# A change to a kernel

A Trainium2 kernel in Tile for eight cores. Each change is traced through the code before it is run; then its result is given, and at the end why.

## The inputs

From the reference program:

~~~python
kernel_name = 'mk_flamingo_gated_d1_seqx_r4_3ae2ac'
~~~

The reference program's inputs, by name, type and shape, before any split over the cores:

~~~text
x: bfloat16 [8, 512, 256]
ctx_1024: bfloat16 [8, 512, 256]
g_xattn: bfloat16 [1]
g_ffn: bfloat16 [1]
L0_xattn_Wq: bfloat16 [256, 256]
L0_xattn_bq: bfloat16 [256]
L0_xattn_Wk: bfloat16 [256, 256]
L0_xattn_bk: bfloat16 [256]
L0_xattn_Wv: bfloat16 [256, 256]
L0_xattn_bv: bfloat16 [256]
L0_xattn_Wo: bfloat16 [256, 256]
L0_xattn_bo: bfloat16 [256]
L0_ffn_clip_x: bfloat16 [1]
L0_ffn_clip_down: bfloat16 [1]
L0_ffn_w_gate: bfloat16 [704, 256]
L0_ffn_w_up: bfloat16 [704, 256]
L0_ffn_w_down: bfloat16 [256, 704]
~~~

## The kernel

This version passes the check below.

~~~python
import contextlib
import ml_dtypes
import numpy as np
import concourse.bass as bass
import concourse.tile as tile
from concourse import mybir
from concourse.libnrt import CoreAddress, get_dma_mask_from_physical, logical_to_physical_core_id
F32 = mybir.dt.float32
BF16 = mybir.dt.bfloat16
F16 = mybir.dt.float16
ALU = mybir.AluOpType
ACT = mybir.ActivationFunctionType
AX = mybir.AxisListType
ENG = mybir.EngineType
MAGIC = 12582912.0
C16 = 1536.0
ALL = ("core_a", "core_b", "hbm")
GRP = [list(range(8))]
def input_shard_spec():
    return {"x": (None, ALL, None), "ctx_1024": (None, ALL, None)}
def kernel(tc, ins, outs):
    nc = tc.nc
    out = outs[0]
    x, ctx = ins["x"], ins["ctx_1024"]
    V, S, G, T = nc.vector, nc.scalar, nc.gpsimd, nc.tensor
    cm = np.zeros((128, 132), np.float32)
    p = np.arange(128)
    cm[:, :128] = np.eye(128)
    cm[:, 128] = (p % 32) < 16
    cm[:, 129] = (p % 32) >= 16
    cm[:, 130] = -cm[:, 129]
    cdram = nc.inline_tensor(cm)
    bdram = nc.inline_tensor(np.eye(128).astype(ml_dtypes.bfloat16))
    es = contextlib.ExitStack()
    with es:
        cp = es.enter_context(tc.sbuf_pool(name="const", bufs=1))
        wp = es.enter_context(tc.sbuf_pool(name="work", bufs=1))
        ps = es.enter_context(tc.psum_pool(name="ps", bufs=1))
        cx = cp.tile([128, 4, 256], BF16, name="cx")
        xt = cp.tile([128, 4, 256], BF16, name="xt")
        identb = cp.tile([128, 128], BF16, name="identb")
        cst = cp.tile([128, 132], F32, name="cst")
        w_sb = {n: cp.tile([128, 2, 256], BF16, name="w" + n) for n in ("Wq", "Wk", "Wv", "Wo")}
        def ld_w(eng, n):
            eng.dma_start(out=w_sb[n][:], in_=ins["L0_xattn_" + n][:, :].rearrange("(c p) n -> p c n", p=128))
        nc.sync.dma_start(out=cx[:], in_=ctx[:, :, :].flatten().rearrange("(t p d) -> p t d", p=128, d=256))
        nc.scalar.dma_start(out=identb[:], in_=bdram[:])
        ld_w(nc.sync, "Wk")
        nc.sync.dma_start(out=xt[:], in_=x[:, :, :].flatten().rearrange("(t p d) -> p t d", p=128, d=256))
        nc.sync.dma_start(out=cst[:], in_=cdram[:])
        ld_w(nc.sync, "Wq")
        ld_w(nc.sync, "Wv")
        wgu = cp.tile([128, 2, 6, 256], BF16, name="wgu")
        wd = cp.tile([128, 2, 704], BF16, name="wd")
        for i, n in enumerate(("L0_ffn_w_gate", "L0_ffn_w_up")):
            nc.sync.dma_start(out=wgu[:, i, 0:5, :], in_=ins[n][0:640, :].rearrange("(c p) d -> p c d", p=128))
            nc.sync.dma_start(out=wgu[0:64, i, 5, :], in_=ins[n][640:704, :])
        nc.sync.dma_start(out=wd[:], in_=ins["L0_ffn_w_down"][:, :].rearrange("(c p) i -> p c i", p=128))
        ld_w(nc.sync, "Wo")
        bq3 = cp.tile([1, 3, 256], BF16, name="bq3")
        nc.scalar.dma_start(out=bq3[:, 1, :], in_=ins["L0_xattn_bk"][:].unsqueeze(0))
        nc.scalar.dma_start(out=bq3[:, 0, :], in_=ins["L0_xattn_bq"][:].unsqueeze(0))
        bo = cp.tile([128, 256], BF16, name="bo")
        sc4 = cp.tile([128, 4], BF16, name="sc4")
        identf = cst[:, :128]
        identh = cp.tile([128, 128], F16, name="identh")
        one1 = cp.tile([1, 64], BF16, name="one1")
        ones16 = cp.tile([128, 1], F16, name="ones16")
        negc = cp.tile([128, 1], F32, name="negc")
        mhalf = cp.tile([128, 4], F32, name="mhalf")
        c16 = cp.tile([128, 1], F32, name="c16")
        dummy = cp.tile([128, 1], F32, name="dummy")
        Qbd = wp.tile([128, 4, 8, 4, 64], F16, name="Qbd")
        wkd = cp.tile([128, 2, 16, 2, 16], BF16, name="wkd")
        wqd = cp.tile([128, 2, 16, 2, 16], BF16, name="wqd")
        bqkd = cp.tile([1, 2, 16, 2, 16], BF16, name="bqkd")
        bqkf = cp.tile([128, 2, 4], F32, name="bqkf")
        front = wp.tile([128, 8192], F16, name="front", tag="E3")
        mKA = front[:, 0:1024].rearrange("p (i k q b) -> p i k q b", i=16, k=2, q=4)
        mKB = front[:, 1024:2048].rearrange("p (i k q b) -> p i k q b", i=16, k=2, q=4)
        xnT = front[:, 2048:4096].rearrange("p (a c t) -> p a c t", a=2, c=2)
        mV = front[0:64, 4096:6144].rearrange("p (b d) -> p b d", b=8)
        KA = wp.tile([128, 8, 16, 2, 4, 8], F16, name="KA")
        KB = wp.tile([128, 8, 16, 2, 4, 8], F16, name="KB")
        Vs = wp.tile([128, 4, 8, 256], F16, name="Vs")
        def dup_w(dst, n, eng):
            for d in range(2):
                eng.tensor_copy(out=dst[:, :, :, d, :], in_=w_sb[n][:].rearrange("p c (h d) -> p c h d", d=16))
        def ln_stats(src, nm):
            st = wp.tile([128, 4, 6], F32, name="st" + nm)
            mv = wp.tile([128, 4, 2], F32, name="mv" + nm)
            ve = wp.tile([128, 4], F32, name="ve" + nm)
            rs = wp.tile([128, 4], F32, name="rs" + nm)
            def one(t):
                V.bn_stats(out=st[:, t, :], in_=src[:, t, :])
                V.bn_aggr(out=mv[:, t, :], in_=st[:, t, :])
                V.tensor_scalar(out=ve[:, t:t + 1], in0=mv[:, t, 1:2], scalar1=1e-5, scalar2=None, op0=ALU.add)
                G.tensor_tensor(out=rs[:, t:t + 1], in0=ve[:, t:t + 1], in1=mhalf[:, t:t + 1], op=ALU.pow)
            return mv, rs, one
        with tc.manual_schedule(engines={ENG.PE, ENG.Activation, ENG.DVE, ENG.Pool}):
            wz = cp.tile([128, 512], BF16, name="wz")
            def warm(n):
                pw = ps.tile([128, 512], F32, name="pw", tag="m", bufs=4)
                for _ in range(n):
                    T.matmul(pw[:], lhsT=wz[:, 0:128], rhs=wz[:], start=True, stop=True)
            V.memset(wz[:], 0.0)
            G.memset(negc[:], -3.0)
            G.memset(one1[:], 1.0)
            G.memset(ones16[:], 1.0)
            S.activation(out=dummy[:], in_=negc[:], func=ACT.Exp)
            V.memset(Qbd[:, 0:3], 0.0)
            nc.gpsimd.dma_start(out=bq3[:, 2, :], in_=ins["L0_xattn_bv"][:].unsqueeze(0))
            for i, n in enumerate(("g_xattn", "g_ffn", "L0_ffn_clip_x", "L0_ffn_clip_down")):
                nc.gpsimd.dma_start(out=sc4[:, i:i + 1], in_=ins[n][:].partition_broadcast(128))
            nc.gpsimd.dma_start(out=bo[:], in_=ins["L0_xattn_bo"][:].partition_broadcast(128))
            G.memset(mhalf[:], -0.5)
            G.memset(Qbd[:, 3], 0.0)
            G.memset(c16[:], C16)
            warm(7)
            cT = wp.tile([128, 2, 512], BF16, name="cT")
            ptc = []
            for dc in range(2):
                pt = ps.tile([128, 512], BF16, name="ptc", tag="m", bufs=4)
                for t in range(4):
                    T.transpose(pt[:, t * 128:(t + 1) * 128], cx[:, t, dc * 128:(dc + 1) * 128], identb[:])
                ptc.append(pt)
            dup_w(wkd, "Wk", V)
            S.copy(out=cT[:, 0], in_=ptc[0][:])
            V.tensor_copy(out=cT[:, 1], in_=ptc[1][:])
            for d in range(2):
                V.tensor_copy(out=bqkd[:, :, :, d, :], in_=bq3[:, 0:2].rearrange("p c (h d) -> p c h d", d=16))
            pb0 = ps.tile([128, 2, 4], F32, name="pb0", tag="sc", bufs=2)
            for i in range(2):
                for qd in range(4):
                    T.matmul(pb0[:, i, qd:qd + 1], lhsT=bqkd[:, i, qd * 4:qd * 4 + 4].rearrange("p a b c -> p (a b c)"), rhs=one1[:, 0:1], start=True, stop=True)
            V.tensor_copy(out=bqkf[:], in_=pb0[:])
            st1 = wp.tile([128, 4, 6], F32, name="st1")
            mv = wp.tile([128, 4, 2], F32, name="mv1")
            ve1 = wp.tile([128, 4], F32, name="ve1")
            rs = wp.tile([128, 4], F32, name="rs1")
            for t in range(4):
                V.bn_stats(out=st1[:, t, :], in_=xt[:, t, :])
            for t in range(4):
                V.bn_aggr(out=mv[:, t, :], in_=st1[:, t, :])
            V.tensor_scalar(out=ve1[:], in0=mv[:, :, 1], scalar1=1e-5, scalar2=None, op0=ALU.add)
            for t in range(4):
                G.tensor_tensor(out=rs[:, t:t + 1], in0=ve1[:, t:t + 1], in1=mhalf[:, t:t + 1], op=ALU.pow)
            bqs = cp.tile([128, 4], F32, name="bqs")
            for qd in range(4):
                pk = ps.tile([128, 8, 2, 2, 16], F32, name="pk", tag="m", bufs=4)
                for dc in range(2):
                    T.matmul(pk[:], lhsT=wkd[:, dc, qd * 4:qd * 4 + 4].rearrange("p a b c -> p (a b c)"), rhs=cT[:, dc, :], start=dc == 0, stop=dc == 1)
                for kp, m_ in enumerate((mKA, mKB)):
                    S.activation(out=m_[:, :, :, qd, :].rearrange("p i k b -> p b k i"), in_=pk[:, :, kp], func=ACT.Identity, bias=bqkf[:, 1, qd:qd + 1])
            V.tensor_scalar(out=bqs[:], in0=bqkf[:, 0, :], scalar1=0.25, scalar2=None, op0=ALU.mult)
            ccm = tc.collective(replica_groups=GRP, shared_outs=[KA[:], KB[:], Vs[:]], sems=3)
            cc = ccm.__enter__()
            flat = "p r i k q b -> p r (i k q b)"
            for K_, m_, sem in ((KA, mKA, cc.sems[0]), (KB, mKB, cc.sems[1])):
                inc = cc.remote_dma_broadcast_einops(K_[:].rearrange(flat), m_.rearrange("p i k q b -> p (i k q b)"), remote_sem=sem, repeat="R p f -> S p R f")
                cc.wait_inc(sem, inc, acquire=[K_[:]])
            xn = wp.tile([128, 4, 256], F32, name="xn")
            for t in range(4):
                V.tensor_scalar(out=xn[:, t, :], in0=xt[:, t, :], scalar1=mv[:, t, 0:1], scalar2=rs[:, t:t + 1],
                                op0=ALU.subtract, op1=ALU.mult)
            dup_w(wqd, "Wq", G)
            warm(3)
            pts = [ps.tile([128, 512], F32, name="pt", tag="m", bufs=4) for dc in range(2)]
            for t in range(4):
                for dc in range(2):
                    T.transpose(pts[dc][:, t * 128:(t + 1) * 128], xn[:, t, dc * 128:(dc + 1) * 128], identf)
            for dc in range(2):
                S.copy(out=xnT[:, 0, dc, :], in_=pts[dc][:])
                V.tensor_tensor(out=xnT[:, 1, dc, :], in0=pts[dc][:], in1=xnT[:, 0, dc, :], op=ALU.subtract)
            warm(2)
            V.tensor_copy(out=identh[:], in_=identf)
            th = cp.tile([128, 4], F32, name="th")
            S.activation(out=th[:, 0:2], in_=sc4[:, 0:2], func=ACT.Tanh)
            S.activation(out=th[:, 2:4], in_=sc4[:, 2:4], func=ACT.Tanh, scale=0.5)
            pqs = []
            for qd in range(4):
                pq = ps.tile([128, 512], F32, name="pq", tag="m", bufs=4)
                n = 0
                for hl in range(2):
                    for dc in range(2):
                        T.matmul(pq[:], lhsT=wqd[:, dc, qd * 4:qd * 4 + 4].rearrange("p a b c -> p (a b c)"), rhs=xnT[:, hl, dc, :], start=n == 0, stop=n == 3)
                        n += 1
                pqs.append(pq)
            def q1(qd):
                qh = front[:, 6144 + 512 * (qd % 2):6656 + 512 * (qd % 2)]
                tq_ = wp.tile([128, 512], F32, name="qt", tag="qf", bufs=2)
                S.activation(out=qh, in_=pqs[qd][:], func=ACT.Identity, scale=0.25, bias=bqs[:, qd:qd + 1])
                G.tensor_scalar(out=tq_[:], in0=qh, scalar1=cst[:, 130:131], scalar2=bqs[:, qd:qd + 1], op0=ALU.mult, op1=ALU.add)
                return tq_
            def q2(qd, tq_):
                qs = front[:, 7168 + 512 * (qd % 2):7680 + 512 * (qd % 2)]
                V.scalar_tensor_tensor(out=qs, in0=pqs[qd][:], scalar=0.25, in1=tq_[:], op0=ALU.mult, op1=ALU.add)
                for hh in range(4):
                    o = Qbd[32 * hh:32 * hh + 32, qd, :, hh, :]
                    i_ = qs[32 * hh:32 * hh + 32, :].rearrange("p (b q) -> p b q", b=8)
                    if hh == 3:
                        S.copy(out=o, in_=i_)
                    else:
                        (G if hh == 2 else V).tensor_copy(out=o, in_=i_)
            t0_ = q1(0)
            t1_ = q1(1)
            q2(0, t0_)
            t0_ = q1(2)
            q2(1, t1_)
            t1_ = q1(3)
            q2(2, t0_)
            q2(3, t1_)
            def vproj(b):
                pv = ps.tile([64, 256], F32, name="pv", tag="m", bufs=4)
                for dc in range(2):
                    T.matmul(pv[:], lhsT=cT[:, dc, b * 64:b * 64 + 64], rhs=w_sb["Wv"][:, dc, :], start=dc == 0, stop=False)
                T.matmul(pv[:], lhsT=one1[:], rhs=bq3[:, 2, :], start=False, stop=True)
                V.tensor_copy(out=mV[:, b, :], in_=pv[:])
            def vsend():
                inc = 0
                for kc in range(4):
                    inc += cc.remote_dma_broadcast_einops(Vs[:, kc].rearrange("p b d -> p (b d)"), mV[kc * 16:kc * 16 + 16].rearrange("p b d -> p (b d)"),
                                                          remote_sem=cc.sems[2], repeat="R p f -> S (R p) f")
                cc.wait_inc(cc.sems[2], inc, acquire=[Vs[:]])
                ccm.__exit__(None, None, None)
            sg = cp.tile([128, 2], F32, name="sg")
            V.tensor_scalar(out=sg[:], in0=th[:, 2:4], scalar1=1.0, scalar2=0.5 / 127.0, op0=ALU.add, op1=ALU.mult)
            def kview(kc, qd, b):
                return (KA, KB)[kc // 2][:, :, :, kc % 2, qd, b].rearrange("p r i -> p (r i)")
            E = [wp.tile([128, 8, 1024], F16, name=f"E{kc}") for kc in range(4)]
            rr = wp.tile([128, 4, 64], F32, name="rr")
            rb = wp.tile([128, 4, 1, 64], F16, name="rb")
            am = wp.tile([128, 14], F32, name="am")
            ainv = wp.tile([128, 14], F32, name="ainv")
            wo_par = cp.tile([128, 2, 2, 256], BF16, name="wo_par")
            xb = wp.tile([128, 4, 256], F32, name="xb")
            pS = {}
            def scores(s):
                kc, b = divmod(s, 8)
                pe = ps.tile([128, 1024], F32, name="pe", tag="sc", bufs=2)
                for qd in range(4):
                    if s == 0:
                        warm(4 if qd < 2 else 3)
                    T.matmul(pe[:, qd * 256:(qd + 1) * 256], lhsT=kview(kc, qd, b),
                             rhs=Qbd[:, qd, b].rearrange("p a q -> p (a q)"), start=True, stop=True)
                S.activation(out=E[kc][:, b], in_=pe[:], func=ACT.Exp, bias=negc[:])
            def pre(eng, kc, b):
                pp = wp.tile([128, 1024], F16, name="pp", bufs=2)
                eng.tensor_tensor(out=pp[:], in0=E[kc][:, b], in1=E[kc][:, b + 1], op=ALU.add)
                return pp[:]
            def sums(kc, src, first=False, last=False):
                if first:
                    pS[kc] = ps.tile([128, 64], F32, name="pS", tag="m", bufs=4)
                for g in range(16):
                    T.matmul(pS[kc][:], lhsT=identh[:], rhs=src[:, g * 64:(g + 1) * 64], start=first and g == 0, stop=last and g == 15)
            def recips(kc):
                V.reciprocal(out=rr[:, kc], in_=pS[kc][:])
                V.tensor_scalar(out=rb[:, kc, 0, :], in0=rr[:, kc], scalar1=512.0, scalar2=None, op0=ALU.mult)
            def mult(eng, kc, b):
                ev = E[kc][:, b].rearrange("p (g q) -> p g q", q=64)
                eng.tensor_tensor(out=ev, in0=ev, in1=rb[:, kc].to_broadcast([128, 16, 64]), op=ALU.mult)
            okh = wp.tile([128, 4, 64], F16, name="okh")
            bad = wp.tile([1, 1], mybir.dt.int32, name="bad")
            def guard(k0, k1):
                V.tensor_scalar(out=okh[:, k0:k1], in0=rr[:, k0:k1], scalar1=1.0 / 6.0e4, scalar2=None, op0=ALU.is_ge)
                V.scalar_tensor_tensor(out=okh[:, k0:k1], in0=rr[:, k0:k1], scalar=50.0, in1=okh[:, k0:k1], op0=ALU.is_le, op1=ALU.mult)
            def wquant(i, c):
                if i < 2:
                    tq = wp.tile([128, 256], F16, name="tq", bufs=2)
                    src, sc = wgu[:, i, c, :], ainv[:, i * 6 + c:i * 6 + c + 1]
                else:
                    tq = wp.tile([128, 704], F16, name="tq2")
                    src, sc = wd[:, c, :], ainv[:, 12 + c:13 + c]
                G.tensor_scalar(out=tq[:], in0=src, scalar1=sc, scalar2=C16, op0=ALU.mult, op1=ALU.add)
                G.tensor_scalar(out=src, in0=tq[:], scalar1=1.0, scalar2=-C16, op0=ALU.mult, op1=ALU.add)
            def xbias(t):
                if t == 0:
                    G.tensor_scalar(out=xb[:, 3, :], in0=bo[:], scalar1=th[:, 0:1], scalar2=None, op0=ALU.mult)
                G.tensor_tensor(out=xb[:, t, :], in0=xb[:, 3, :], in1=xt[:, t, :], op=ALU.add)
            wjobs = [("x", 0), ("x", 1), ("x", 2), ("x", 3)] + [(i, c) for i in range(2) for c in range(6)] + [(2, 0), (2, 1)]
            pend = {}
            for s in range(32):
                kc, b = divmod(s, 8)
                scores(s)
                if s in (0, 1, 2, 3, 4, 7, 11, 12):
                    vproj((0, 1, 2, 3, 4, 7, 11, 12).index(s))
                if kc < 3:
                    if b == 5:
                        sums(kc, pend[kc, 0], first=True)
                    elif b == 6:
                        sums(kc, pend[kc, 2])
                else:
                    if b == 4:
                        sums(3, E[3][:, 0], first=True)
                    elif b == 5:
                        sums(3, E[3][:, 1])
                    elif b == 6:
                        sums(3, pend[3, 2])
                    elif b == 7:
                        sums(3, E[3][:, 4])
                        sums(3, E[3][:, 5])
                if kc and b == 0:
                    sums(kc - 1, pend[kc - 1, 4])
                elif kc and b == 1:
                    sums(kc - 1, E[kc - 1][:, 6])
                elif kc and b == 2:
                    sums(kc - 1, E[kc - 1][:, 7], last=True)
                if b == 4:
                    pend[kc, 2] = pre(V, kc, 2)
                if b == 6 and kc < 3:
                    pend[kc, 4] = pre(V, kc, 4)
                if kc and b == 3:
                    recips(kc - 1)
                if kc == 3 and b >= 3:
                    for m in ((0, 1), (2, 3), (4,), (5, 6), (7,))[b - 3]:
                        mult(V, 2, m)
                elif s >= 11 and s < 27:
                    k_, m = divmod(s - 11, 8)
                    mult(V, k_, m)
                if s in (5, 7):
                    i = s // 7
                    V.tensor_reduce(out=am[:, i * 6:i * 6 + 6], in_=wgu[:, i], axis=AX.X, op=ALU.max, apply_absolute_value=True)
                elif s == 8:
                    V.tensor_reduce(out=am[:, 12:14], in_=wd[:], axis=AX.X, op=ALU.max, apply_absolute_value=True)
                    V.tensor_scalar(out=am[:], in0=am[:], scalar1=1e-30, scalar2=1.0 / 127.0, op0=ALU.max, op1=ALU.mult)
                    V.reciprocal(out=ainv[:], in_=am[:])
                elif s == 9:
                    for par in range(2):
                        V.tensor_scalar(out=wo_par[:, par], in0=w_sb["Wo"][:], scalar1=cst[:, 128 + par:129 + par], scalar2=None, op0=ALU.mult)
                if s == 1:
                    G.memset(wgu[64:128, :, 5, :], 0.0)
                if s == 13:
                    vsend()
                if b == 2 and kc < 3:
                    pend[kc, 0] = pre(G, kc, 0)
                elif wjobs and (s >= 9 or s >= 4 and wjobs[0][0] == "x"):
                    j = wjobs.pop(0)
                    xbias(j[1]) if j[0] == "x" else wquant(*j)
            assert not wjobs, wjobs
            wguT = wp.tile([128, 2, 2, 768], BF16, name="wguT")
            wdT = wp.tile([128, 6, 256], BF16, name="wdT")
            def wguT_make(i):
                pt = ps.tile([128, 2, 1024], BF16, name="ptw", tag="sc", bufs=2)
                for dc in range(2):
                    for c in range(6):
                        T.transpose(pt[:, dc, c * 128:(c + 1) * 128], wgu[:, i, c, dc * 128:(dc + 1) * 128], identb[:])
                S.copy(out=wguT[:, i], in_=pt[:, :, 0:768])
            def wdT_make(ic):
                n = 128 if ic < 5 else 64
                pt = ps.tile([128, 256], BF16, name="ptd", tag="m", bufs=4)
                for c in range(2):
                    T.transpose(pt[:n, c * 128:(c + 1) * 128], wd[:, c, ic * 128:ic * 128 + n], identb[:])
                S.copy(out=wdT[:n, ic, :], in_=pt[:n, :])
            sums(3, E[3][:, 6])
            sums(3, E[3][:, 7], last=True)
            recips(3)
            po2 = [ps.tile([128, 2, 2, 2, 64], F32, name="po", tag="m", bufs=4) for _ in range(4)]
            def av(kc, b):
                po = po2[b // 2]
                for half in range(2):
                    for j in range(4):
                        hp = half * 4 + j
                        T.matmul(po[32 * j:32 * j + 32, half, :, b % 2, :], lhsT=Vs[:, kc, b, 32 * hp:32 * hp + 32],
                                 rhs=E[kc][:, b, hp * 128:hp * 128 + 128],
                                 start=kc == 0 and b % 2 == 0 and half == 0,
                                 stop=kc == 3 and b % 2 == 1 and half == 1, tile_position=(0, 32 * j))
            for kc in range(3):
                for b in range(8):
                    av(kc, b)
            for b in range(3):
                mult(V, 3, b)
            guard(0, 4)
            pf = ps.tile([1, 256], F32, name="pf", tag="sc", bufs=2)
            T.matmul(pf[:], lhsT=ones16[:], rhs=okh[:].rearrange("p a q -> p (a q)"), start=True, stop=True)
            mult(V, 3, 3)
            mult(V, 3, 4)
            okc = wp.tile([1, 1], F32, name="okc")
            V.tensor_reduce(out=okc[:], in_=pf[:], axis=AX.X, op=ALU.min)
            V.tensor_scalar(out=bad[:], in0=okc[:], scalar1=127.5, scalar2=None, op0=ALU.is_lt)
            mult(V, 3, 5)
            mult(V, 3, 6)
            mult(G, 3, 7)
            OT = wp.tile([128, 2, 4, 2, 2, 128], F16, name="OT")
            x1 = wp.tile([128, 4, 256], F32, name="x1")
            xn2 = wp.tile([128, 4, 256], F32, name="xn2", tag="xn")
            mx4 = wp.tile([128, 4], F32, name="mx4")
            nmr = wp.tile([128, 4], F32, name="nmr")
            mv2, rs2, one2 = ln_stats(x1, "2")
            py = {}
            px2 = {}
            def o_evac(bp):
                pin = po2[bp][:].rearrange("p h r b q -> p (h r b q)")
                oh = OT[:, 0, bp].rearrange("p h r q -> p (h r q)")
                ol = OT[:, 1, bp].rearrange("p h r q -> p (h r q)")
                S.activation(out=oh, in_=pin, func=ACT.Copy, scale=1.0 / 512)
                V.scalar_tensor_tensor(out=ol, in0=pin, scalar=1.0 / 512, in1=oh, op0=ALU.mult, op1=ALU.subtract)
            def wo(bp):
                pt = ps.tile([128, 256], F32, name="py", tag="sc" if bp < 2 else "m", bufs=2 if bp < 2 else 4)
                py[bp] = pt[:]
                n = 0
                for hl in range(2):
                    for half in range(2):
                        for par in range(2):
                            T.matmul(py[bp], lhsT=OT[:, hl, bp, half, par, :], rhs=wo_par[:, par, half, :],
                                     start=n == 0, stop=n == 7)
                            n += 1
            def ln2a(t):
                V.scalar_tensor_tensor(out=x1[:, t, :], in0=py[t], scalar=th[:, 0:1], in1=xb[:, t, :], op0=ALU.mult, op1=ALU.add)
                one2(t)
            def ln2b(t):
                V.scalar_tensor_tensor(out=nmr[:, t:t + 1], in0=mv2[:, t, 0:1], scalar=-1.0, in1=rs2[:, t:t + 1], op0=ALU.mult, op1=ALU.mult)
                S.activation(out=xn2[:, t, :], in_=x1[:, t, :], func=ACT.Identity, scale=rs2[:, t:t + 1], bias=nmr[:, t:t + 1])
                V.tensor_reduce(out=mx4[:, t:t + 1], in_=xn2[:, t, :], axis=AX.X, op=ALU.max, apply_absolute_value=True)
                for dc in range(2):
                    if t == 0:
                        px2[dc] = ps.tile([128, 512], F32, name="px2", tag="m", bufs=4)
                    T.transpose(px2[dc][:, t * 128:(t + 1) * 128], xn2[:, t, dc * 128:(dc + 1) * 128], identf)
            for b in range(8):
                av(3, b)
            def exact_softmax():
                mx2 = wp.tile([128, 2, 64], F32, name="mx2", tag="cT")
                mxp, mxa = mx2[:, 0], mx2[:, 1]
                sd = xn2
                for kc in range(4):
                    for rnd in range(2):
                        for b in range(8):
                            pe = ps.tile([128, 1024], F32, name="pe", tag="sc", bufs=2)
                            for qd in range(4):
                                T.matmul(pe[:, qd * 256:(qd + 1) * 256], lhsT=kview(kc, qd, b),
                                         rhs=Qbd[:, qd, b].rearrange("p a q -> p (a q)"), start=True, stop=True)
                            if rnd == 0:
                                V.tensor_reduce(out=mxp if b else mxa, in_=pe[:].rearrange("p (g q) -> p q g", q=64), axis=AX.X, op=ALU.max)
                                if b:
                                    V.tensor_tensor(out=mxa, in0=mxa, in1=mxp, op=ALU.max)
                            else:
                                V.tensor_tensor(out=sd[:].rearrange("p t (g q) -> p (t g) q", q=64), in0=pe[:].rearrange("p (g q) -> p g q", q=64),
                                                in1=mxa.unsqueeze(1).to_broadcast([128, 16, 64]), op=ALU.subtract)
                                S.activation(out=E[kc][:, b], in_=sd[:].rearrange("p t d -> p (t d)"), func=ACT.Exp)
                    V.tensor_reduce(out=mxp, in_=E[kc][:].rearrange("p b (g q) -> p q b g", q=64), axis=AX.XY, op=ALU.add)
                    V.reciprocal(out=rr[:, kc], in_=mxp)
                    V.tensor_scalar(out=rb[:, kc, 0, :], in0=rr[:, kc], scalar1=512.0, scalar2=None, op0=ALU.mult)
                    for b in range(8):
                        mult(V, kc, b)
                for kc in range(4):
                    for b in range(8):
                        av(kc, b)
            flag = nc.values_load(bad[:], engines=(ENG.PE, ENG.Activation, ENG.DVE), min_val=0, max_val=1)
            with tc.If(flag > 0):
                exact_softmax()
            o_evac(0)
            o_evac(1)
            o_evac(2)
            wo(0)
            wo(1)
            wo(2)
            ln2a(0)
            o_evac(3)
            wo(3)
            ln2a(1)
            ln2b(0)
            ln2a(2)
            ln2b(1)
            wguT_make(0)
            ln2a(3)
            ln2b(2)
            ln2b(3)
            wguT_make(1)
            S.activation(out=dummy[:], in_=negc[:], func=ACT.Silu)
            warm(2)
            def allmax(part, n, nm):
                g8 = wp.tile([128, 8, n], F32, name="g8" + nm)
                with tc.collective(replica_groups=GRP, shared_outs=[g8[:]], sems=1) as cc:
                    (recv,) = cc.sems
                    inc = cc.remote_dma_broadcast_einops(g8[:], part, remote_sem=recv, repeat="R p f -> S p R f")
                    cc.wait_inc(recv, inc, acquire=[g8[:]])
                m1 = wp.tile([128, 1], F32, name="m1" + nm)
                V.tensor_reduce(out=m1[:], in_=g8[:].rearrange("p r f -> p (r f)"), axis=AX.X, op=ALU.max)
                pm = ps.tile([128, 128], F32, name="pm" + nm, tag="m", bufs=4)
                T.matmul(pm[:], lhsT=m1[:].to_broadcast([128, 128]), rhs=identf, start=True, stop=True)
                m2 = wp.tile([128, 1], F32, name="m2" + nm)
                V.tensor_reduce(out=m2[:], in_=pm[:], axis=AX.X, op=ALU.max)
                return m2
            gx = allmax(mx4[:], 4, "x")
            eva = wp.tile([128, 4, 8, 256], BF16, name="eva", tag="KA")
            ev = [eva[:, t] for t in range(4)]
            G.memset(eva[:].rearrange("p t r d -> p (t r d)").bitcast(F32), 0.0)
            sx = wp.tile([128, 1], F32, name="sx")
            V.tensor_scalar(out=sx[:], in0=gx[:], scalar1=1e-30, scalar2=sg[:, 0:1], op0=ALU.max, op1=ALU.mult)
            isx = wp.tile([128, 1], F32, name="isx")
            V.reciprocal(out=isx[:], in_=sx[:])
            xq = [wp.tile([128, 512], F16, name=f"xq{dc}") for dc in range(2)]
            warm(4)
            def clip(v):
                V.tensor_scalar(out=v, in0=v, scalar1=C16 + 127, scalar2=C16 - 128, op0=ALU.min, op1=ALU.max)
            def unmagic(v, eng):
                eng.tensor_scalar(out=v, in0=v, scalar1=C16, scalar2=None, op0=ALU.subtract)
            S.activation(out=xq[1][:], in_=px2[1][:], func=ACT.Identity, scale=isx[:], bias=c16[:])
            V.tensor_scalar(out=xq[0][:], in0=px2[0][:], scalar1=isx[:], scalar2=C16, op0=ALU.mult, op1=ALU.add)
            for dc in range(2):
                clip(xq[dc][:])
                unmagic(xq[dc][:], V)
            sgu = wp.tile([128, 12], F32, name="sgu")
            V.tensor_scalar(out=sgu[:], in0=am[:, 0:12], scalar1=sx[:], scalar2=None, op0=ALU.mult)
            h = wp.tile([128, 6, 512], F32, name="h", tag="E1")
            hm = wp.tile([128, 6], F32, name="hm")
            G.memset(hm[:], 0.0)
            G.memset(h[64:128, 5, :], 0.0)
            swdB = wp.tile([128, 256], F32, name="swdB")
            for ic in range(6):
                n = 128 if ic < 5 else 64
                if ic % 2 == 0:
                    pgt = ps.tile([128, 2, 512], F32, name="pg", tag="sc", bufs=2)
                    pg = [pgt[:, 0, :], pgt[:, 1, :]]
                else:
                    pg = [ps.tile([128, 512], F32, name="pgm", tag="m", bufs=4)[:] for _ in range(2)]
                for i in range(2):
                    for dc in range(2):
                        T.matmul(pg[i][:n, :], lhsT=wguT[:, i, dc, ic * 128:ic * 128 + n], rhs=xq[dc][:], start=dc == 0, stop=dc == 1)
                sl = wp.tile([128, 512], F32, name="sl", tag="qf", bufs=2)
                S.activation(out=sl[:n], in_=pg[0][:n, :], func=ACT.Silu, scale=sgu[:n, ic:ic + 1])
                if ic in (1, 3):
                    us = wp.tile([128, 512], F32, name="us", tag="pp", bufs=2)
                    S.activation(out=us[:n], in_=pg[1][:n, :], func=ACT.Copy, scale=sgu[:n, 6 + ic:7 + ic])
                    G.tensor_tensor(out=h[:n, ic, :], in0=us[:n], in1=sl[:n], op=ALU.mult)
                else:
                    V.scalar_tensor_tensor(out=h[:n, ic, :], in0=pg[1][:n, :], scalar=sgu[:n, 6 + ic:7 + ic], in1=sl[:n],
                                           op0=ALU.mult, op1=ALU.mult)
                for k in {0: (0,), 2: (2, 1), 4: (4, 3), 5: (5,)}.get(ic, ()):
                    m = 128 if k < 5 else 64
                    V.tensor_reduce(out=hm[:m, k:k + 1], in_=h[:m, k, :], axis=AX.X, op=ALU.max, apply_absolute_value=True)
            pb = ps.tile([128, 256], F32, name="pb", tag="m", bufs=4)
            for c in range(2):
                T.matmul(pb[:, c * 128:(c + 1) * 128], lhsT=am[:, 12 + c:13 + c].to_broadcast([128, 128]), rhs=identf, start=True, stop=True)
            for ic in range(6):
                wdT_make(ic)
            gh = allmax(hm[:], 6, "h")
            warm(5)
            sh = wp.tile([128, 1], F32, name="sh")
            V.tensor_scalar(out=sh[:], in0=gh[:], scalar1=1e-30, scalar2=sg[:, 1:2], op0=ALU.max, op1=ALU.mult)
            ish = wp.tile([128, 1], F32, name="ish")
            V.reciprocal(out=ish[:], in_=sh[:])
            V.tensor_scalar(out=swdB[:], in0=pb[:], scalar1=th[:, 1:2], scalar2=sh[:], op0=ALU.mult, op1=ALU.mult)
            mine = [wp.tile([128, 256], BF16, name=f"mine{t}", tag=("tq2", "cT", "xq0", "xq1")[t]) for t in range(4)]
            hqa = wp.tile([128, 4, 6, 128], F16, name="hqa", tag="E2")
            hqs = [hqa[:, t] for t in range(4)]
            def hq1(t):
                hv = h[:, :, t * 128:(t + 1) * 128]
                if t == 0:
                    V.tensor_scalar(out=hqs[t], in0=hv, scalar1=ish[:], scalar2=C16, op0=ALU.mult, op1=ALU.add)
                else:
                    S.activation(out=hqs[t], in_=hv, func=ACT.Identity, scale=ish[:], bias=c16[:])
            def hq2(t):
                clip(hqs[t])
                unmagic(hqs[t], V)
                pd = ps.tile([128, 256], F32, name="pd", tag="m", bufs=4)
                for ic in range(6):
                    n = 128 if ic < 5 else 64
                    T.matmul(pd[:], lhsT=hqs[t][:n, ic, :], rhs=wdT[:n, ic, :], start=ic == 0, stop=ic == 5)
                return pd
            def fin(t, pd):
                td = wp.tile([128, 256], F32, name="td", bufs=2)
                V.tensor_tensor(out=td[:], in0=pd[:], in1=swdB[:], op=ALU.mult)
                V.tensor_tensor(out=mine[t][:], in0=td[:], in1=x1[:, t, :], op=ALU.add)
            for t in range(4):
                hq1(t)
            pds = {}
            pds[0] = hq2(0)
            pds[1] = hq2(1)
            fin(0, pds[0])
            pds[2] = hq2(2)
            fin(1, pds[1])
            pds[3] = hq2(3)
            fin(2, pds[2])
            fin(3, pds[3])
        with tc.collective(replica_groups=GRP, shared_outs=[eva[:]], sems=4) as cc:
            for arm in tc.SwitchCoreId([ENG.Pool], n=128):
                rank = arm.logical % 8
                phys = [logical_to_physical_core_id(arm.logical - rank + r, arm.node_id_4) for r in range(8)]
                root = CoreAddress.from_physical(phys[0])
                if rank:
                    mask = get_dma_mask_from_physical(int(arm) % 128, phys[0])
                    for t in range(4):
                        cc.remote_dma(ev[t][:, rank, :], mine[t][:], remote_sem=cc.sems[t], pid=root.pnc, routing_id=root.rid, dma_engine_mask=mask)
                else:
                    cc.wait_entry_barrier(synchronizes=[eva[:]])
                    inc = sum(bin(get_dma_mask_from_physical(phys[r], phys[0])).count("1") for r in range(1, 8))
                    for t in range(4):
                        cc.wait_inc(cc.sems[t], inc, acquire=[ev[t]])
        ov = out[:, :, :].rearrange("(t c) (r q) d -> c t q r d", c=2, r=8)
        for t in range(4):
            for c in range(2):
                eng = nc.sync if c else nc.scalar
                eng.dma_start(out=ov[c, t, :, 0], in_=mine[t][64 * c:64 * c + 64, :])
                eng.dma_start(out=ov[c, t, :, 1:8], in_=ev[t][64 * c:64 * c + 64, 1:8, :])
~~~

## The check

Each version is built for the chip and then run in the instruction-level simulator with its race detector on. The run must end, and the outputs must be finite and agree with the reference within bounds. A version can fail by a data race, a semaphore race, a deadlock, NaN or inf, wrong values, a read of memory that it has not written, or a refusal by the build. The simulator fills memory that was never written with NaN and refuses most reads of bytes that still belong to an earlier tile. Tile gives a tile its slot at its first write; tiles of one tag take their slots in the order in which the code first writes them, while other ready work may be reordered; a deadlock over slots is found when the kernel is built. The race detector takes semaphore waits and drains, with what follows from them, as order. Queue order serves between TensorE's matmuls and transposes, except in the row-tile case below; on another engine it does not order a compute instruction's write after an earlier compute instruction's read, whatever the distance. It also counts as data races, when nothing orders them, two engines on one PSUM bank and 32-partition quadrant, reads included; two matmuls from different row tiles of one tiling mode into one bank and quadrant; and two Pool instructions in which different Q7 cores both read or both write the same 16 partitions, the cores being counted from each operand's start partition. A wait on an engine's compute instruction covers its earlier compute instructions. Most reads of SBUF or PSUM bytes last written under another tensor's name are refused, padding included.

## Change 1, to the kernel above

~~~diff
--- before.py
+++ after.py
@@ -418,33 +418,47 @@
             for b in range(8):
                 av(3, b)
             def exact_softmax():
-                mx2 = wp.tile([128, 2, 64], F32, name="mx2", tag="cT")
-                mxp, mxa = mx2[:, 0], mx2[:, 1]
+                mx5 = wp.tile([128, 5, 64], F32, name="mx5", tag="cT")
+                mxp = mx5[:, 4]
                 sd = xn2
+                def rescore(kc, b):
+                    pe = ps.tile([128, 1024], F32, name="pe", tag="sc", bufs=2)
+                    for qd in range(4):
+                        T.matmul(pe[:, qd * 256:(qd + 1) * 256],
+                                 lhsT=(KA, KB)[kc // 2][:, :, :, kc % 2, qd, bass.ds(b, 1)].rearrange("p r i o -> p (r i o)"),
+                                 rhs=Qbd[:, qd, bass.ds(b, 1)].rearrange("p o a q -> p (o a q)"), start=True, stop=True)
+                    return pe
+                V.memset(mx5[:], -3.0e38)
+                with tc.For_i(0, 8, hint_engines=()) as b:
+                    for kc in range(4):
+                        pe = rescore(kc, b)
+                        V.tensor_reduce(out=mxp, in_=pe[:].rearrange("p (g q) -> p q g", q=64), axis=AX.X, op=ALU.max)
+                        V.tensor_tensor(out=mx5[:, kc], in0=mx5[:, kc], in1=mxp, op=ALU.max)
+                with tc.For_i(0, 8, hint_engines=()) as b:
+                    for kc in range(4):
+                        pe = rescore(kc, b)
+                        V.tensor_tensor(out=sd[:].rearrange("p t (g q) -> p (t g) q", q=64), in0=pe[:].rearrange("p (g q) -> p g q", q=64),
+                                        in1=mx5[:, kc].unsqueeze(1).to_broadcast([128, 16, 64]), op=ALU.subtract)
+                        S.activation(out=E[kc][:, bass.ds(b, 1)].rearrange("p o f -> p (o f)"), in_=sd[:].rearrange("p t d -> p (t d)"), func=ACT.Exp)
                 for kc in range(4):
-                    for rnd in range(2):
-                        for b in range(8):
-                            pe = ps.tile([128, 1024], F32, name="pe", tag="sc", bufs=2)
-                            for qd in range(4):
-                                T.matmul(pe[:, qd * 256:(qd + 1) * 256], lhsT=kview(kc, qd, b),
-                                         rhs=Qbd[:, qd, b].rearrange("p a q -> p (a q)"), start=True, stop=True)
-                            if rnd == 0:
-                                V.tensor_reduce(out=mxp if b else mxa, in_=pe[:].rearrange("p (g q) -> p q g", q=64), axis=AX.X, op=ALU.max)
-                                if b:
-                                    V.tensor_tensor(out=mxa, in0=mxa, in1=mxp, op=ALU.max)
-                            else:
-                                V.tensor_tensor(out=sd[:].rearrange("p t (g q) -> p (t g) q", q=64), in0=pe[:].rearrange("p (g q) -> p g q", q=64),
-                                                in1=mxa.unsqueeze(1).to_broadcast([128, 16, 64]), op=ALU.subtract)
-                                S.activation(out=E[kc][:, b], in_=sd[:].rearrange("p t d -> p (t d)"), func=ACT.Exp)
                     V.tensor_reduce(out=mxp, in_=E[kc][:].rearrange("p b (g q) -> p q b g", q=64), axis=AX.XY, op=ALU.add)
                     V.reciprocal(out=rr[:, kc], in_=mxp)
                     V.tensor_scalar(out=rb[:, kc, 0, :], in0=rr[:, kc], scalar1=512.0, scalar2=None, op0=ALU.mult)
-                    for b in range(8):
-                        mult(V, kc, b)
-                for kc in range(4):
-                    for b in range(8):
-                        av(kc, b)
-            flag = nc.values_load(bad[:], engines=(ENG.PE, ENG.Activation, ENG.DVE), min_val=0, max_val=1)
+                    e_ = E[kc][:].rearrange("p b (g q) -> p (b g) q", q=64)
+                    V.tensor_tensor(out=e_, in0=e_, in1=rb[:, kc].to_broadcast([128, 128, 64]), op=ALU.mult)
+                osb = KA[:].rearrange("p r i k q b -> p (r i k q b)").bitcast(F32)[:, 0:2048].rearrange("p (b h r q) -> p b h r q", b=8, h=2, r=2)
+                with tc.For_i(0, 8, hint_engines=()) as b:
+                    pd = ps.tile([128, 2, 512], F32, name="pe", tag="sc", bufs=2)
+                    for half in range(2):
+                        for kc in range(4):
+                            T.matmul(pd[:, half, :], lhsT=Vs[:, kc, bass.ds(b, 1), half * 128:half * 128 + 128].rearrange("p o d -> p (o d)"),
+                                     rhs=E[kc][:, bass.ds(b, 1), half * 512:half * 512 + 512].rearrange("p o f -> p (o f)"), start=kc == 0, stop=kc == 3)
+                        for j in range(4):
+                            V.tensor_copy(out=osb[32 * j:32 * j + 32, bass.ds(b, 1), half].rearrange("p o r q -> p (o r q)"), in_=pd[32 * j:32 * j + 32, half, j * 128:j * 128 + 128])
+                for bp in range(4):
+                    for half in range(2):
+                        V.tensor_copy(out=po2[bp][:, half].rearrange("p r b q -> p b r q"), in_=osb[:, 2 * bp:2 * bp + 2, half])
+            flag = nc.values_load(bad[:])
             with tc.If(flag > 0):
                 exact_softmax()
             o_evac(0)
~~~

### Trace

1. Hunks in order.
 - `mx5` replaces `mx2` under tag "cT". It holds four per-kc maxima and a scratch column.
 - `rescore` issues the score matmuls with a register index `bass.ds(b, 1)` into a `pe` tile, tag "sc".
 - A memset plus two `For_i` loops replace the unrolled max and exp rounds.
 - The normalisation becomes one `tensor_tensor` per kc.
 - `osb` is an F32 view of the first 8192 bytes of `KA`.
 - A third loop recomputes the value product into `pd`, tag "sc", and copies diagonal blocks to `osb`. Eight copies then put them into `po2`.
 - `values_load(bad[:])` loses its engine list and its bounds.

2. Tag "cT". The old tile `cT` has 2*512*2 = 2048 bytes. `mx5` has 5*64*4 = 1280 bytes, so the slot keeps its size. The first-write order is `cT`, `mx5`, then `mine[1]` much later. `cT` is last read by `vproj` at s = 12, before the If, so the slot is free when `V.memset(mx5[:], -3.0e38)` runs. That memset covers all five columns, and no column is read before it is written.

3. First loop, b = 0. For kc = 0, `rescore(0, 0)` writes `pe[:, 0:256]` through `pe[:, 768:1024]`. These are two banks, and each matmul is inside one. Quadrant qd = 1 shares a bank with qd = 0. Does its `start=True` spoil the first group? The PSUM page of the Trainium skill says that `first_mm` clears bits and not data, and neither group accumulates further. The reduce views `pe` as p q g, giving 64 maxima over 16 groups, and `mx5[:, 0]` becomes max(-3e38, maxima). In trip b = 4 the same column takes the fifth maximum, and in b = 7 the eighth. The old code used the first value as seed; real scores are far above -3e38, so the results are equal.

4. Slots in that loop. Four `pe` tiles per trip share two buffers. Tile 3 waits for the reduce of tile 1, which precedes it in program order on DVE. No later instruction is needed to release a slot, and `pf` in the same tag was read by the `okc` reduce before the If. No cycle appears.

5. Index shapes. `KA` is [128, 8, 16, 2, 4, 8]; after `kc % 2`, `qd` and `ds(b,1)` the remaining dims are r (step 1024), i (step 64) and o (count 1). Merging r and i is regular, since 16*64 = 1024. Merging the size-one o depends on how the builder treats a unit dim whose step is not contiguous; the printed code does not show that. A count of one adds no address, so the operand itself is expressible as 128 elements at step 64. `Vs[..., ds(b,1), 128 wide]` and the `osb` slice have the same kind of unit dim. The partition axis is untouched in all of them.

6. Second loop. DVE subtracts `mx5[:, kc]` broadcast to [128, 16, 64] from `pe`. One input is PSUM and one SBUF, which is legal for VectorE. It writes `sd`, which ACT reads into `E[kc][:, b]`. The next kc rewrites `sd`, a write after ACT's read; Tile tracks `xn2` and emits the wait. Trips 0, 4 and 7 write slices 0, 4 and 7 of each E, so all eight exist before the sum.

7. Normalisation. The reduction to `mxp` is F32, with the reciprocal into `rr` and the 512 scale into `rb`. `e_` has shape [128, 128, 64]; `rb[:, kc]` is [128, 1, 64] and is broadcast to the same shape. Both SBUF inputs start at partition 0. This equals eight `mult` calls.

8. Is `osb` in range, and are the `KA` bytes free? `KA` has 8192 F16 = 16384 bytes = 4096 F32; 2048 are taken, and 8*2*2*64 = 2048. `KA` was filled by other cores, but `cc.wait_inc` acquired it and `ccm.__exit__` closed that collective at s = 13. Its last readers are the `rescore` matmuls of loop two, before loop three. The name stays `KA`, and every float read later was written through `osb`. `eva` takes the slot afterwards, with Tile ordering its memset behind the new DVE accesses.

9. Third loop, b = 0. For half = 0, four matmuls with [128,128] weights and 512 columns fill bank 0 of `pd`, starting at kc = 0 and stopping at kc = 3. Block j takes rows 32j..32j+31 and columns j*128..j*128+127, which is `Vs[32*hp]` against `E[hp*128]` with hp = 4*half + j. This matches `av`. DVE reads bank 0 while PE writes half 1 in bank 1: different banks. Trip b = 7 does the same with slice 7. The 32-partition copies keep the start quadrant 32j on both sides.

10. Return to `po2`. The output view p b r q of [r, b, q] receives `osb[:, 2*bp:2*bp+2, half]`, ordered b, r, q. For bp = 3 this is b = 6, 7. The dtype is F32, so the PSUM write rule holds. The earlier `av` matmuls and the later `o_evac` readers touch the same tiles, which Tile orders. No matmul later accumulates on them under the old flags.

11. `values_load(bad[:])`. The loops have an all-engine back edge, so every engine must take the same branch; the old list lacked Pool and SP. The wider load appears to serve that. `bad` is written by `V.tensor_scalar(out=bad[:]...` before the load. Could Pool stall the branch? Its last item ahead is `mult(G, 3, 7)`, which needs only `E[3]` and `rb`. SP holds only input loads before it. The collectives of `allmax` come after the branch on each core, and the loop barrier is local. If one core branches and another does not, the others wait in `allmax` but nothing circular forms.

12. Weighing. If `bad` is zero the whole body is skipped and only the build and the wider branch matter; if it is one, the arithmetic above matches the old branch. What remains is the builder's treatment of `For_i` inside `If` under the manual schedule, and the unit-dim merges; the printed lines show neither. The riskiest new access is the overwrite of `KA` through `osb`, closed by the end of the second loop and `cc.wait_inc`. A pass is expected, with a build refusal as the main alternative.

Verdict before the run: it passes the check (chance of passing: 75 in 100).

### Result

The version passed the check.

## Why change 1 passed

A near version deadlocked:

~~~text
concourse.bass_interp.DeadlockException: Deadlock detected!
Tile osb_1446 (needed by I-1447, BassTileLoopBlock from kernel.py::450) is waiting for a slot of tag 'KA' of pool 'work' (bufs=1); all of that tag's slots are held by KA_146.
If the tiles on a line above must be live at the same time, raise bufs= for their tag or give some of them another tag.
Core 0, ins I-1471, InstTensorCopy from kernel.py::460 deadlocked waiting for instruction I-1462, InstTensorCopy from kernel.py::457 to complete in instruction I-1471
Core 0, ins I-1471, InstTensorCopy from kernel.py::460 deadlocked waiting for instruction I-1459, InstTensorCopy from kernel.py::457 to complete in instruction I-1471
[cut]
~~~

From that version to this one:

~~~diff
--- before.py
+++ after.py
@@ -447,5 +447,5 @@
                     e_ = E[kc][:].rearrange("p b (g q) -> p (b g) q", q=64)
                     V.tensor_tensor(out=e_, in0=e_, in1=rb[:, kc].to_broadcast([128, 128, 64]), op=ALU.mult)
-                osb = wp.tile([128, 8, 2, 2, 64], F32, name="osb", tag="KA")
+                osb = KA[:].rearrange("p r i k q b -> p (r i k q b)").bitcast(F32)[:, 0:2048].rearrange("p (b h r q) -> p b h r q", b=8, h=2, r=2)
                 with tc.For_i(0, 8, hint_engines=()) as b:
                     pd = ps.tile([128, 2, 512], F32, name="pe", tag="sc", bufs=2)
~~~

The place most easily broken is the scratch `osb`, needed inside `with tc.If(flag > 0)` while `KA` is still a live tile of a tag with one buffer. The line that keeps it right is `osb = KA[:].rearrange(...).bitcast(F32)[:, 0:2048]`: a view asks for no slot. `KA` is 16384 bytes a partition, the view takes 8192, and the `rescore` matmuls, the last readers of `KA` as keys, stand in the first two loops, ahead of the writes through `osb`.

The near version had `wp.tile([128, 8, 2, 2, 64], F32, name="osb", tag="KA")`. Its message says that `osb_1446`, needed by loop block I-1447, waits for tag 'KA' (bufs=1), whose only slot is held by `KA_146`. So the deciding rule, from the message, is that a new tile needs a free slot at the loop block. Why `KA_146` was not released there the message does not say; likely the release of a tile first written outside the If cannot take effect within it.

`mx5` in the same branch also takes a tag's slot, but the last reads of `cT`, in `vproj`, precede the If. `eva` takes tag "KA" only after the If. Whether the check's inputs enter the branch is not shown, so its arithmetic may be not run.

On a chip. No chip run of this version is shown, and a pass in the simulator leaves that open.

The trace in hindsight. Step 8 decided it: the bytes fit, the readers of `KA` come first, and "The name stays `KA`". It did not test what a fresh tile in that tag would do, so the slot risk was met only in part; steps 2 and 4 checked slots for "cT" and "sc". The sizes recount correctly: 2048 and 1280 bytes, 4096 and 2048 F32 elements. Step 5 left the unit-dim merges open and step 12 left `For_i` inside `If` open; the pass shows that the build accepts both. Step 11's reason for the wider load, "appears to serve that", is a guess that the result does not isolate.

To carry over. When a conditional branch needs scratch in a single-buffer tag whose holder was written outside the branch and is still read inside it, check whether the scratch is a new tile, which must wait for that slot, or a view of the holder, which needs none but must come after its last reads.
